# A change to a kernel

A Trainium2 kernel in raw Bass for eight cores. Each change is traced through the code before it is run; then its result is given, and at the end why.

## The inputs

From the reference program:

~~~python
kernel_name = 'mk_adaln_d1_jaxref_2048_d534ad'
def setup_inputs(seed: int = 0):
    np.random.seed(seed)
    _w = jnp.asarray
    def _L0_attn_setup():
        import jax, jax.numpy as jnp
        import numpy as np
        B, S, DIM = (2, 2048, 2048)
        NUM_HEADS, HEAD_DIM, KV_PER = (16, 128, 1)
        NUM_KV = NUM_HEADS * KV_PER
        QKV_OUT = (NUM_HEADS + 2 * NUM_KV) * HEAD_DIM
        key = jax.random.key(seed)
        k1, k2, k3 = jax.random.split(key, 3)
        x = jax.random.normal(k1, (B, S, DIM), dtype=jnp.float32)
        w_qkv = jax.random.normal(k2, (DIM, QKV_OUT), dtype=jnp.float32) * DIM ** (-0.5)
        w_out = jax.random.normal(k3, (NUM_HEADS * HEAD_DIM, DIM), dtype=jnp.float32) * (NUM_HEADS * HEAD_DIM) ** (-0.5)
        return {'x': x, 'w_qkv': w_qkv, 'w_out': w_out}
    _L0_attn_in = _L0_attn_setup()
    def _L0_ffn_setup():
        import jax, jax.numpy as jnp
        import numpy as np
        BLOCK_SIZE = 128
        TOP_K = 16
        key = jax.random.key(seed)
        ks = jax.random.split(key, 6)
        B, S, D = (4, 2048, 2048)
        I, R, NB = (8192, 128, 64)
        s = lambda k, shape, fan_in: jax.random.normal(k, shape, jnp.float32) * (1.0 / np.sqrt(fan_in))
        return {'x': jax.random.normal(ks[0], (B, S, D), jnp.float32), 'gate_w': s(ks[1], (I, D), D), 'up_w': s(ks[2], (I, D), D), 'down_w': s(ks[3], (D, I), I), 'router_w1': s(ks[4], (R, D), D), 'router_w2': s(ks[5], (NB, R), R)}
    _L0_ffn_in = _L0_ffn_setup()
    _L0_c = _w((lambda *s: np.random.randn(*s).astype(np.float32) * 0.05)(8, 2048))
    _L0_wmod = _w((lambda *s: np.random.randn(*s).astype(np.float32) * 0.05)(2048, 6 * 2048) * (2048 ** -0.5))
    _d = {
        "L0_attn_x": _L0_attn_in["x"],
        "L0_attn_w_qkv": _L0_attn_in["w_qkv"],
        "L0_attn_w_out": _L0_attn_in["w_out"],
        "L0_ffn_gate_w": _L0_ffn_in["gate_w"],
        "L0_ffn_up_w": _L0_ffn_in["up_w"],
        "L0_ffn_down_w": _L0_ffn_in["down_w"],
        "L0_ffn_router_w1": _L0_ffn_in["router_w1"],
        "L0_ffn_router_w2": _L0_ffn_in["router_w2"],
        "L0_c": _L0_c,
        "L0_wmod": _L0_wmod,
    }
    _x0 = _d["L0_attn_x"]
    _d["L0_attn_x"] = jax.random.normal(jax.random.fold_in(jax.random.key(seed), 1), (8, 2048, 2048), dtype=_x0.dtype)
    del _x0
    return _d
~~~

## The kernel

This version passes the check below.

~~~python
import numpy as np
import concourse.bass as bass
import concourse.mybir as mybir
from concourse.bass_utils import run_bass_kernel_spmd
F32 = mybir.dt.float32
BF16 = mybir.dt.bfloat16
AF = mybir.ActivationFunctionType
OP = mybir.AluOpType
AX = mybir.AxisListType.X
S, D, NT, NDC, H, I, NB = 2048, 2048, 16, 16, 16, 8192, 64
EXP_BIAS = -12.0
QK_SCALE = 1.0 / 128.0 ** 0.5
NSLOT = H * 32
GRP = 8
NGRP = NB // GRP
class Chain:
    def __init__(self, e, sem):
        self.e, self.sem, self.n = e, sem, 0
    def step(self, ins):
        ins.then_inc(self.sem, 1)
        self.n += 1
    def last(self):
        if self.n:
            self.e.wait_ge(self.sem, self.n)
class Fills:
    def __init__(self):
        self.v, self.q, self.k, self.tr = {}, {}, {}, {}
        self.n = 0
        for s in range(4):
            for t in range(4):
                self.v[0, 4 * s + t] = self.take()
            self.q[0, s] = self.take()
            self.k[0, s] = self.take()
        for s in range(NSLOT):
            if self.has_tr(s):
                self.tr[self.tr_of(s)] = self.take()
            if s % 2 == 0:
                f = self.at(s)
                if f:
                    kind, a, b = f
                    {"v": self.v, "q": self.q, "k": self.k}[kind][a, b] = self.take()
        self.tr[63] = self.take()
    def take(self):
        self.n += 1
        return self.n - 1
    @staticmethod
    def has_tr(s):
        return s % 8 == 2 and s >= 10
    @staticmethod
    def tr_of(s):
        return (s - 10) // 8
    @staticmethod
    def at(s):
        h, r = divmod(s, 32)
        j = r // 2
        if h < 14:
            if j % 2 == 0:
                return "v", h // 2 + 1, (h % 2) * 8 + j // 2
            j //= 2
        elif h == 15 or j >= 8:
            return None
        return ("q" if j < 4 else "k"), h + 1, j % 4
    def w_last(self, w):
        return (self.q if w % 2 == 0 else self.k)[w // 2, 3]
FILL = Fills()
def ffn_round(r):
    first = ((0, 0), (0, 1), (0, 2), (1, 0), (1, 1), (1, 2), (0, 3), (1, 3))
    return first[r] if r < 8 else divmod(r, 4)
BLOCK_END = {}
for _r in range(4 * NB):
    BLOCK_END[ffn_round(_r)[0]] = _r
def build_nc():
    nc = bass.Bass("TRN2", target_bir_lowering=False)
    x_hbm = nc.dram_tensor("x", [S, D], F32, kind="ExternalInput").ap()
    c_h = nc.dram_tensor("c", [1, D], F32, kind="ExternalInput").ap()
    wmod_h = nc.dram_tensor("wmod", [6 * D, D], F32, kind="ExternalInput").ap()
    wqk_h = nc.dram_tensor("wqk", [H * 2 * 128, D], F32, kind="ExternalInput").ap()
    wv_h = nc.dram_tensor("wv", [8 * 128, 2 * D], F32, kind="ExternalInput").ap()
    wout_h = nc.dram_tensor("w_out", [4 * 128, 8192], F32, kind="ExternalInput").ap()
    wgu_h = nc.dram_tensor("wgu", [I, 2 * D], F32, kind="ExternalInput").ap()
    wd_h = nc.dram_tensor("wd", [I, D], F32, kind="ExternalInput").ap()
    r1_h = nc.dram_tensor("r1T", [128, D], F32, kind="ExternalInput").ap()
    r2_h = nc.dram_tensor("r2T", [128, NB], F32, kind="ExternalInput").ap()
    y_hbm = nc.dram_tensor("y", [S, D], F32, kind="ExternalOutput").ap()
    acc_h = nc.dram_tensor("acc", [S, D], F32, kind="Internal").ap()
    vec_h = nc.dram_tensor("vec", [2, D], F32, kind="Internal").ap()
    maskT_h = nc.dram_tensor("maskT", [NB, S], BF16, kind="Internal").ap()
    def alloc(name, shape, dt):
        return nc.alloc_sbuf_tensor(name, shape, dt).ap()
    ident = alloc("ident", [128, 128], BF16)
    identf = alloc("identf", [128, 128], F32)
    r2T = alloc("r2T_sb", [128, NB], F32)
    modv = alloc("modv", [128, 96], F32)
    parts = alloc("parts", [128, 256], F32)
    ca1 = alloc("ca1", [128, 16], F32)
    cb1 = alloc("cb1", [128, 16], F32)
    gcol = alloc("gcol", [128, 32], F32)
    gtmp = alloc("gtmp", [128, 32], F32)
    bnst = alloc("bnst", [128, 24], F32)
    mv = alloc("mv", [128, 32], F32)
    lnt = alloc("lnt", [128, 8], F32)
    rstd = alloc("rstd", [128, 16], F32)
    nmr = alloc("nmr", [128, 16], F32)
    inv4 = alloc("inv4", [128, 8], F32)
    m8 = alloc("m8", [128, 8], F32)
    R1 = alloc("R1", [128, 32768], BF16)
    R2 = alloc("R2", [128, 32768], BF16)
    M = alloc("M", [128, 37952], BF16)
    PS = nc.alloc_psum_tensor("PS", [128, 4096], F32).ap()
    def bank(i):
        return PS[:, 512 * i:512 * (i + 1)]
    def bankb(i):
        return bank(i).bitcast(BF16)
    def mb(byte, n):
        return M[:, byte // 2:byte // 2 + n]
    def mf(byte, n):
        return M[:, byte // 2:byte // 2 + 2 * n].bitcast(F32)
    hT = R1.rearrange("p (c t) -> p c t", c=16)
    combT = R2.rearrange("p (c t) -> p c t", c=16)
    h2T = combT
    x_a = [R2[:, 4096 * j:4096 * (j + 1)].bitcast(F32) for j in range(8)]
    pt = [mb(2048 * j, 1024) for j in range(2)]
    qT = [mb(4096 + 8192 * j, 2048) for j in range(2)]
    kT = [mb(8192 + 8192 * j, 2048) for j in range(2)]
    vv = [mb(20480 + 8256 * j, 4128).rearrange("p (t h j) -> p t h j", t=16, h=2) for j in range(2)]
    cst = [mb(36992 + 1024 * j, 512) for j in range(2)]
    wqk = [mb(39040 + 4096 * j, 2048).rearrange("p (c j) -> p c j", c=16) for j in range(3)]
    wv = [mb(51328 + 8192 * j, 4096).rearrange("p (c j) -> p c j", c=16) for j in range(2)]
    wm = [mb(67712 + 1024 * j, 512) for j in range(4)]
    silu_rep = mb(71808, 2048)
    wm_p = [mb(4096 + 4096 * j, 2048) for j in range(8)]
    c_rep = x_a[7]
    xs = [mf(b, 2048) for b in (51328, 59520, 4096, 20480, 12288)]
    ga_rep = mf(39040, 2048)
    lo = [mb(47232 + 1024 * j, 512) for j in range(4)]
    f32b = [mf(2048 * j, 512) for j in range(2)]
    r1f = xs[4]
    r1hi = mb(67712, 2048).rearrange("p (c j) -> p c j", c=16)
    r1lo = mb(71808, 2048).rearrange("p (c j) -> p c j", c=16)
    rr = mf(32832, 512)
    lg = mf(34880, 256)
    lz = mf(35904, 64)
    lz2 = mf(36160, 64)
    mask_tm = mb(36416, 256)
    mask_fm = mb(36928, 512)[0:64, :]
    wo = [R1[:, 8192 * j:8192 * (j + 1)].rearrange("p (c j) -> p c j", c=16) for j in range(4)]
    gu = [R1[:, 4096 * j:4096 * (j + 1)].rearrange("p (a c j) -> p a c j", a=2, c=16) for j in range(3)]
    hid = R1[:, 16384:32768].rearrange("p (b t) -> p b t", b=GRP)
    mrep = [mb(39040 + 1024 * j, 512) for j in range(8)]
    sil = [mb(28736 + 1024 * j, 512) for j in range(2)]
    um = [mb(30784 + 1024 * j, 512) for j in range(2)]
    wd = [mb(b + 4096 * j, 2048) for b in (4096, 51328) for j in range(4)]
    ys = [mf(20480, 2048), R1[:, 12288:16384].bitcast(F32), mf(67712, 2048)]
    gb_rep = [mf(0, 1024), mf(47232, 1024)]
    def sem(name):
        return nc.alloc_semaphore(name)
    s_gi, s_mk4 = sem("gp_init"), sem("mask_part")
    s_con, s_one, s_c, s_r2 = sem("con"), sem("ones"), sem("c_in"), sem("r2_in")
    s_dv = sem("dve_step")
    s_silu = sem("silu_c")
    s_wmp = [sem(f"wmp_in{j}") for j in range(8)]
    s_wm = [sem(f"wm_in{j}") for j in range(4)]
    s_mod, s_ca1, s_stt = sem("mod"), sem("ca1"), sem("mod_piece")
    s_xa = [sem(f"x_in{j}") for j in range(8)]
    s_var, s_rt, s_ln, s_xh = sem("ln_var"), sem("ln_root"), sem("ln_stat"), sem("xhat")
    s_t, s_ta, s_td = sem("x_tr"), sem("x_ev_act"), sem("x_ev_dve")
    s_wqk = [sem(f"wqk_in{j}") for j in range(3)]
    s_wv = [sem(f"wv_in{j}") for j in range(2)]
    s_u, s_ue = sem("fill_mm"), sem("fill_ev")
    s_s, s_exp, s_pv, s_cst = sem("s_mm"), sem("exp"), sem("pv_mm"), sem("norm")
    s_gc, s_vec, s_ga, s_gb = sem("gate_cols"), sem("vec_out"), sem("ga_in"), sem("gb_in")
    s_cb1 = sem("cb1")
    s_wo = [sem(f"wo_in{j}") for j in range(4)]
    s_r1, s_r1s = sem("r1_in"), sem("r1_split")
    s_op, s_x1 = sem("op_mm"), sem("x1")
    s_xs = [sem(f"xs_in{j}") for j in range(5)]
    s_xo = [sem(f"x1_out{j}") for j in range(5)]
    s_var2, s_rt2, s_ln2, s_xh2 = sem("ln2_var"), sem("ln2_root"), sem("ln2_stat"), sem("xhat2")
    s_t2, s_f, s_hi, s_lo = sem("h2_tr"), sem("h2_f32"), sem("h2_hi"), sem("h2_lo")
    s_z, s_rr, s_lg, s_mk = sem("rz_mm"), sem("rr"), sem("lg_mm"), sem("mask")
    s_mt, s_mf, s_mo = sem("mask_tr"), sem("mask_fm"), sem("mask_out")
    s_mr = [sem(f"mrep_in{j}") for j in range(8)]
    s_gu = [sem(f"gu_in{j}") for j in range(3)]
    s_wd = [sem(f"wd_in{j}") for j in range(8)]
    s_g, s_up, s_si, s_um, s_hid = sem("g_mm"), sem("u_mm"), sem("silu"), sem("um"), sem("hid")
    s_dn, s_y = sem("dn_mm"), sem("y_add")
    s_yi = [sem(f"y_in{j}") for j in range(3)]
    s_yo = [sem(f"y_out{j}") for j in range(3)]
    def pe_fill(e, u, kind, a, b, first, last):
        dst = bank(6 + u % 2)
        if first == 0:
            if u >= 2:
                e.wait_ge(s_ue, u - 1)
            if kind == "v":
                e.wait_ge(s_wv[a % 2], 16 * (a // 2 + 1))
            else:
                w = 2 * a + (kind == "k")
                e.wait_ge(s_wqk[w % 3], 16 * (w // 3 + 1))
        for dc in range(first, last):
            if kind == "v":
                mm = e.matmul(dst[:, 0:256], hT[:, dc, b * 128:(b + 1) * 128], wv[a % 2][:, dc, :],
                              start=(dc == 0), stop=(dc == 15))
            else:
                w = 2 * a + (kind == "k")
                mm = e.matmul(dst, wqk[w % 3][:, dc, :], hT[:, dc, b * 512:(b + 1) * 512],
                              start=(dc == 0), stop=(dc == 15))
        if last == 16:
            mm.then_inc(s_u, 1)
    def pe_head_tr(e, qi):
        u = FILL.tr[qi]
        e.wait_ge(s_ue, u - 1)
        e.wait_ge(s_cst, qi + 1)
        for st in range(4):
            mm = e.matmul(bankb(6 + u % 2)[:, st * 128:(st + 1) * 128],
                          cst[qi % 2][:, st * 128:(st + 1) * 128], ident,
                          start=(st == 0), stop=(st == 3), is_transpose=True)
        mm.then_inc(s_u, 1)
    def pe_x_tr(e, t, strip, dc):
        if t >= 4:
            e.wait_ge(s_ta if t % 2 == 0 else s_td, (t - 4) // 2 + 1)
        for k in range(4):
            i = 4 * strip + k
            if dc == 0:
                e.wait_ge(s_xh, i + 1)
            mm = e.matmul(bank(t % 4)[:, k * 128:(k + 1) * 128], x_a[i % 8][:, dc * 128:(dc + 1) * 128],
                          identf, start=(k == 0), stop=(k == 3), is_transpose=True)
        mm.then_inc(s_t, 1)
    def pe_scores(e, s):
        h, r = divmod(s, 32)
        q, g = divmod(r, 8)
        if s >= 2:
            e.wait_ge(s_exp, s - 1)
        if r == 0:
            e.wait_ge(s_ue, FILL.q[h, 3] + 1)
        if q == 0 and g % 2 == 0:
            e.wait_ge(s_ue, FILL.k[h, g // 2] + 1)
        for k in range(2):
            t = 2 * g + k
            mm = e.matmul(bank(2 * (s % 2) + k), kT[h % 2][:, t * 128:(t + 1) * 128],
                          qT[h % 2][:, q * 512:(q + 1) * 512], start=True, stop=True)
        mm.then_inc(s_s, 1)
    def pe_values(e, s):
        h, r = divmod(s, 32)
        q, g = divmod(r, 8)
        if s % 64 == 0:
            e.wait_ge(s_ue, FILL.v[h // 2, 15] + 1)
        if g == 0 and s:
            e.wait_ge(s_cst, s // 8)
        e.wait_ge(s_exp, s + 1)
        for k in range(2):
            for st in range(4):
                mm = e.matmul(bank(4 + st // 2)[:, (st % 2) * 129:(st % 2) * 129 + 129],
                              pt[s % 2][:, k * 512 + st * 128:k * 512 + (st + 1) * 128],
                              vv[(h // 2) % 2][:, 2 * g + k, h % 2, :],
                              start=(g == 0 and k == 0 and st % 2 == 0), stop=(g == 7 and k == 1),
                              skip_group_check=True)
        mm.then_inc(s_pv, 1)
    def pe_h2_tr(e, s, dc):
        t = 16 * s + dc
        if t >= 2:
            e.wait_ge(s_hi, t - 1)
        else:
            e.wait_ge(s_cst, 64)
        for k in range(4):
            i = 4 * s + k
            if dc == 0:
                e.wait_ge(s_xh2, i + 1)
            mm = e.matmul(bank(4 + t % 2)[:, k * 128:(k + 1) * 128], xs[i % 5][:, dc * 128:(dc + 1) * 128],
                          identf, start=(k == 0), stop=(k == 3), is_transpose=True)
        mm.then_inc(s_t2, 1)
        if dc >= 2:
            pe_router(e, s, dc - 2)
        if dc == 15:
            pe_router(e, s, 14)
            pe_router(e, s, 15)
    def pe_router(e, s, dc):
        t = 16 * s + dc
        if dc == 0:
            if s == 0:
                e.wait_ge(s_r1s, 2)
                e.wait_ge(s_ue, FILL.n)
            else:
                e.wait_ge(s_mf, s)
        e.wait_ge(s_hi, t + 1)
        hi_v = h2T[:, dc, s * 512:(s + 1) * 512]
        e.matmul(bank(6), r1hi[:, dc, :], hi_v, start=(dc == 0), stop=False)
        e.matmul(bank(6), r1lo[:, dc, :], hi_v, start=False, stop=False)
        e.wait_ge(s_lo, t + 1)
        e.matmul(bank(6), r1hi[:, dc, :], lo[t % 4], start=False, stop=(dc == 15)).then_inc(s_z, 1)
    def pe_logits(e, s):
        e.wait_ge(s_rr, s + 1)
        if s == 0:
            e.wait_ge(s_r2, 16)
            e.wait_ge(s_ue, FILL.n)
        else:
            e.wait_ge(s_mk, s)
        for tt in range(4):
            mm = e.matmul(bank(7)[:, tt * 64:(tt + 1) * 64], rr[:, tt * 128:(tt + 1) * 128], r2T,
                          start=True, stop=True, skip_group_check=True)
        mm.then_inc(s_lg, 1)
    def pe_mask_tr(e, s):
        e.wait_ge(s_mk, s + 1)
        for tt in range(4):
            mm = e.matmul(bankb(6)[0:64, tt * 128:(tt + 1) * 128], mask_tm[:, tt * 64:(tt + 1) * 64], ident,
                          start=(tt == 0), stop=(tt == 3), is_transpose=True)
        mm.then_inc(s_mt, 1)
    def pe(e):
        e.wait_ge(s_con, 4)
        t = 0
        for dc in range(NDC):
            for strip in range(2):
                pe_x_tr(e, t, strip, dc)
                t += 1
        u = 0
        for strip in range(4):
            if strip >= 2:
                for dc in range(NDC):
                    pe_x_tr(e, t, strip, dc)
                    t += 1
            done = (32, 32, 48, 64)[strip]
            e.wait_ge(s_ta, done // 2)
            e.wait_ge(s_td, done // 2)
            for k in range(4):
                pe_fill(e, u + k, "v", 0, 4 * strip + k, 0, 16)
            pe_fill(e, u + 4, "q", 0, strip, 0, 16)
            pe_fill(e, u + 5, "k", 0, strip, 0, 16)
            u += 6
        e.wait_ge(s_one, 2)
        pe_scores(e, 0)
        for s in range(NSLOT):
            if s + 1 < NSLOT:
                pe_scores(e, s + 1)
            if FILL.has_tr(s):
                pe_head_tr(e, FILL.tr_of(s))
            f = FILL.at(s - s % 2)
            if f:
                kind, a, b = f
                tile = {"v": FILL.v, "q": FILL.q, "k": FILL.k}[kind][a, b]
                pe_fill(e, tile, kind, a, b, 8 * (s % 2), 8 * (s % 2) + 8)
            pe_values(e, s)
        for i in range(NT):
            for n in range(4):
                k = 4 * i + n
                if k >= 4:
                    e.wait_ge(s_x1, k - 3)
                else:
                    e.wait_ge(s_exp, NSLOT)
                    e.wait_ge(s_wo[n], 16)
                if i % 4 == 0 and n == 0:
                    e.wait_ge(s_ue, FILL.tr[60 + i // 4] + 1)
                for c in range(16):
                    mm = e.matmul(bank(k % 4), combT[:, c, i * 128:(i + 1) * 128], wo[n][:, c, :],
                                  start=(c == 0), stop=(c == 15))
                mm.then_inc(s_op, 1)
                if k == 0:
                    pe_head_tr(e, 63)
                if i >= 4:
                    s = (i - 4) // 4
                    if i % 4 == 0 and n >= 2:
                        for dc in range(8 * n - 16, 8 * n - 8):
                            pe_h2_tr(e, s, dc)
                    if i % 4 == 1 and n == 0:
                        pe_logits(e, s)
                    if i % 4 == 1 and n == 3:
                        pe_mask_tr(e, s)
        for G in range(NGRP):
            for r in range(32 * G, 32 * G + 32):
                b, strip = ffn_round(r)
                if r < 2:
                    e.wait_ge(s_x1, 61 + 2 * r)
                else:
                    e.wait_ge(s_si, r - 1)
                e.wait_ge(s_gu[b % 3], 16 * (b // 3 + 1))
                e.wait_ge(s_hi, 16 * (strip + 1))
                for dc in range(16):
                    mm = e.matmul(bank(2 * (r % 2)), gu[b % 3][:, 0, dc, :],
                                  h2T[:, dc, strip * 512:(strip + 1) * 512],
                                  start=(dc == 0), stop=(dc == 15))
                mm.then_inc(s_g, 1)
                if r < 2:
                    e.wait_ge(s_x1, 62 + 2 * r)
                else:
                    e.wait_ge(s_um, r - 1)
                for dc in range(16):
                    mm = e.matmul(bank(2 * (r % 2) + 1), gu[b % 3][:, 1, dc, :],
                                  h2T[:, dc, strip * 512:(strip + 1) * 512],
                                  start=(dc == 0), stop=(dc == 15))
                mm.then_inc(s_up, 1)
                if 1 <= r <= 4:
                    for dc in range(4 * r - 4, 4 * r):
                        pe_h2_tr(e, 3, dc)
                if r == 5:
                    pe_logits(e, 3)
                if r == 6:
                    pe_mask_tr(e, 3)
            if G == 0:
                e.wait_ge(s_mf, 4)
            for i in range(NT):
                for n in range(4):
                    k = G * 64 + 4 * i + n
                    if k >= 4:
                        e.wait_ge(s_y, k - 3)
                    if i % 4 == 0 and n == 0:
                        e.wait_ge(s_hid, 32 * G + 29 + i // 4)
                    for b in range(GRP):
                        if i == 0 and n == 0:
                            e.wait_ge(s_wd[b], 16 * (G + 1))
                        mm = e.matmul(bank(4 + k % 4), hid[:, b, i * 128:(i + 1) * 128],
                                      wd[b][:, n * 512:(n + 1) * 512], start=(b == 0), stop=(b == GRP - 1))
                    mm.then_inc(s_dn, 1)
    def act_root(e, i, var, root):
        e.wait_ge(var, i + 1)
        e.activation(lnt[:, 1:2], lnt[:, 0:1], AF.Sqrt).then_inc(root, 1)
    def act_xhat(e, i):
        act_root(e, i, s_var, s_rt)
        e.wait_ge(s_ln, i + 1)
        e.activation(x_a[i % 8], x_a[i % 8], AF.Identity, scale=rstd[:, i:i + 1], bias=nmr[:, i:i + 1]
                     ).then_inc(s_xh, 1)
    def act_x_ev(e, t, strip, dc):
        e.wait_ge(s_t, t + 1)
        e.wait_ge(s_ca1, dc + 1)
        e.activation(hT[:, dc, strip * 512:(strip + 1) * 512], bank(t % 4), AF.Identity,
                     scale=ca1[:, dc:dc + 1], bias=modv[:, dc:dc + 1]).then_inc(s_ta, 1)
    def act_xhat2(e, i):
        e.wait_ge(s_ln2, i + 1)
        e.wait_ge(s_xo[i % 5], 16 * (i // 5 + 1))
        e.activation(xs[i % 5], xs[i % 5], AF.Identity, scale=rstd[:, i:i + 1], bias=nmr[:, i:i + 1]
                     ).then_inc(s_xh2, 1)
    def act_hi(e, s, dc):
        t = 16 * s + dc
        e.wait_ge(s_t2, t + 1)
        if t >= 2:
            e.wait_ge(s_lo, t - 1)
        else:
            e.wait_ge(s_cb1, 1)
        e.activation(f32b[t % 2], bank(4 + t % 2), AF.Identity, scale=cb1[:, dc:dc + 1],
                     bias=modv[:, 48 + dc:49 + dc]).then_inc(s_f, 1)
        e.activation(h2T[:, dc, s * 512:(s + 1) * 512], bank(4 + t % 2), AF.Identity,
                     scale=cb1[:, dc:dc + 1], bias=modv[:, 48 + dc:49 + dc]).then_inc(s_hi, 1)
    def act_rr(e, s):
        e.wait_ge(s_z, 16 * (s + 1))
        if s:
            e.wait_ge(s_lg, s)
        e.activation(rr, bank(6), AF.Silu).then_inc(s_rr, 1)
    def act(e):
        e.wait_ge(s_c, 16)
        e.activation(silu_rep, c_rep, AF.Silu).then_inc(s_silu, 1)
        for i in range(8):
            act_xhat(e, i)
        for dc in range(NDC):
            act_x_ev(e, 2 * dc, 0, dc)
        for i in range(8, 12):
            act_xhat(e, i)
        for dc in range(0, 8, 2):
            act_x_ev(e, 32 + dc, 2, dc)
        act_xhat(e, 12)
        for dc in range(8, 16, 2):
            act_x_ev(e, 32 + dc, 2, dc)
        for i in range(13, 16):
            act_xhat(e, i)
        for dc in range(0, 16, 2):
            act_x_ev(e, 48 + dc, 3, dc)
        for s in range(NSLOT):
            e.wait_ge(s_s, s + 1)
            if s >= 2:
                e.wait_ge(s_pv, s - 1)
            else:
                e.wait_ge(s_con, 5)
            e.activation(pt[s % 2], PS[:, 1024 * (s % 2):1024 * (s % 2) + 1024], AF.Exp,
                         bias=gtmp[:, 31:32], scale=QK_SCALE).then_inc(s_exp, 1)
        for i in range(NT):
            if i >= 4 and i % 4 == 0:
                for dc in range(16):
                    act_hi(e, i // 4 - 1, dc)
            act_root(e, i, s_var2, s_rt2)
            if i >= 4 and i % 4 == 0:
                act_rr(e, i // 4 - 1)
            act_xhat2(e, i)
        for r in range(4 * NB):
            if 2 <= r <= 5:
                for dc in range(4 * r - 8, 4 * r - 4):
                    act_hi(e, 3, dc)
            if r == 5:
                act_rr(e, 3)
            e.wait_ge(s_g, r + 1)
            if r >= 2:
                e.wait_ge(s_hid, r - 1)
            e.activation(sil[r % 2], bank(2 * (r % 2)), AF.Silu).then_inc(s_si, 1)
    def dve_var(e, c, i, done):
        c.last()
        c.step(e.bn_aggr(mv[:, 2 * i:2 * i + 2], bnst))
        c.last()
        e.tensor_scalar(lnt[:, 0:1], mv[:, 2 * i + 1:2 * i + 2], 1e-5, None, OP.add).then_inc(done, 1)
    def dve_rstd(e, c, i, var, root, done):
        ve, sd, r0, a, b = (lnt[:, j:j + 1] for j in range(5))
        e.wait_ge(root, i + 1)
        c.step(e.reciprocal(r0, sd))
        c.last()
        e.wait_ge(var, i + 1)
        c.step(e.scalar_tensor_tensor(a, r0, r0, ve, OP.mult, OP.mult))
        c.last()
        c.step(e.tensor_scalar(b, a, -0.5, 1.5, OP.mult, OP.add))
        c.last()
        c.step(e.tensor_mul(rstd[:, i:i + 1], r0, b))
        c.last()
        e.scalar_tensor_tensor(nmr[:, i:i + 1], mv[:, 2 * i:2 * i + 1], -1.0, rstd[:, i:i + 1],
                               OP.mult, OP.mult).then_inc(done, 1)
    def dve_stat(e, c, i):
        xt = x_a[i % 8]
        e.wait_ge(s_xa[i % 8], 16 * (i // 8 + 1))
        if i:
            e.wait_ge(s_ln, i)
        for q in range(4):
            c.step(e.bn_stats(bnst[:, 6 * q:6 * q + 6], xt[:, 512 * q:512 * (q + 1)]))
        dve_var(e, c, i, s_var)
    def dve_x_ev(e, t, strip, dc):
        e.wait_ge(s_t, t + 1)
        e.wait_ge(s_ca1, dc + 1)
        e.tensor_scalar(hT[:, dc, strip * 512:(strip + 1) * 512], bank(t % 4), ca1[:, dc:dc + 1],
                        modv[:, dc:dc + 1], OP.mult, OP.add).then_inc(s_td, 1)
    def dve_fill_ev(e, u, kind, a, b):
        e.wait_ge(s_u, u + 1)
        src = bank(6 + u % 2)
        if kind == "v":
            e.tensor_copy(vv[a % 2][:, b, :, 0:128], src[:, 0:256].rearrange("p (a c) -> p a c", a=2)
                          ).then_inc(s_ue, 1)
        else:
            dst = (qT if kind == "q" else kT)[a % 2]
            e.tensor_copy(dst[:, b * 512:(b + 1) * 512], src).then_inc(s_ue, 1)
    def dve_head_ev(e, qi):
        u = FILL.tr[qi]
        h, q = divmod(qi, 4)
        e.wait_ge(s_u, u + 1)
        e.tensor_copy(combT[:, h, q * 512:(q + 1) * 512], bankb(6 + u % 2)[:, 0:512]).then_inc(s_ue, 1)
    def dve_norm(e, c, qi):
        acc = PS[:, 2048:3072].rearrange("p (b r) -> p b r", b=2)[:, :, 0:258] \
            .rearrange("p b (a j) -> p b a j", a=2)
        iv = inv4[:, 4 * (qi % 2):4 * (qi % 2) + 4].rearrange("p (b a j) -> p b a j", b=2, a=2)
        e.wait_ge(s_pv, 8 * qi + 8)
        if qi >= 2:
            e.wait_ge(s_u, FILL.tr[qi - 2] + 1)
        c.step(e.reciprocal(iv, acc[:, :, :, 128:129]))
        c.last()
        e.tensor_tensor(cst[qi % 2].rearrange("p (b a j) -> p b a j", b=2, a=2), acc[:, :, :, 0:128],
                        iv.to_broadcast([128, 2, 2, 128]), OP.mult).then_inc(s_cst, 1)
    def dve_gates(e, c, g):
        src = modv[:, 32 + 48 * g:48 + 48 * g]
        ta, tb = gtmp[:, 0:16], gcol[:, 16 * g:16 * g + 16]
        c.last()
        c.step(e.tensor_scalar(ta, src, 0.0, 2.0, OP.is_ge, OP.mult))
        c.step(e.scalar_tensor_tensor(tb, src, -1.0, src, OP.mult, OP.max))
        c.last()
        c.step(e.tensor_scalar(ta, ta, -1.0, None, OP.add))
        c.last()
        e.scalar_tensor_tensor(tb, tb, 0.25, ta, OP.max, OP.mult).then_inc(s_gc, 1)
    def dve_x1(e, c, i, n):
        k = 4 * i + n
        if n == 0:
            e.wait_ge(s_xs[i % 5], 16 * (i // 5 + 1))
            if i == 0:
                e.wait_ge(s_ga, 16)
            else:
                e.wait_ge(s_ln2, i)
        e.wait_ge(s_op, k + 1)
        c.step(e.tensor_mul(bank(k % 4), bank(k % 4), ga_rep[:, n * 512:(n + 1) * 512]))
        c.last()
        xn = xs[i % 5][:, n * 512:(n + 1) * 512]
        e.tensor_add(xn, bank(k % 4), xn).then_inc(s_x1, 1)
        e.wait_ge(s_x1, k + 1)
        c.step(e.bn_stats(bnst[:, 6 * n:6 * n + 6], xn))
    def dve_ln2(e, c, i):
        dve_var(e, c, i, s_var2)
        dve_rstd(e, c, i, s_var2, s_rt2, s_ln2)
    def dve_lo(e, s, dc):
        t = 16 * s + dc
        e.wait_ge(s_f, t + 1)
        e.wait_ge(s_hi, t + 1)
        if t >= 4:
            e.wait_ge(s_z, t - 3)
        e.tensor_sub(lo[t % 4], f32b[t % 2], h2T[:, dc, s * 512:(s + 1) * 512]).then_inc(s_lo, 1)
    def dve_top(e, c, s):
        e.wait_ge(s_lg, s + 1)
        if s:
            e.wait_ge(s_mt, s)
        c.step(e.tensor_copy(lg, bank(7)[:, 0:256]))
        for tt in range(4):
            lgt = lg[:, tt * 64:(tt + 1) * 64]
            if tt:
                e.wait_ge(s_mk4, 3 * s + tt)
            elif s:
                e.wait_ge(s_mk, s)
            c.last()
            c.step(e.max(out=m8, in_=lgt))
            c.last()
            c.step(e.match_replace(out=lz, in_to_replace=m8, in_values=lgt, imm_value=-1e30))
            c.last()
            c.step(e.max(out=m8, in_=lz))
            c.last()
            c.step(e.match_replace(out=lz2, in_to_replace=m8, in_values=lz, imm_value=-1e30))
            c.last()
            e.tensor_tensor(mask_tm[:, tt * 64:(tt + 1) * 64], lgt, lz2, OP.not_equal
                            ).then_inc(s_mk4 if tt < 3 else s_mk, 1)
    def dve_mask_fm(e, s):
        e.wait_ge(s_mt, s + 1)
        if s:
            e.wait_ge(s_mo, 16 * s)
        e.tensor_copy(mask_fm, bankb(6)[0:64, 0:512]).then_inc(s_mf, 1)
    def dve_round(e, r):
        e.wait_ge(s_up, r + 1)
        e.wait_ge(s_mr[r % 8], 16 * (r // 8 + 1))
        b, strip = ffn_round(r)
        if r >= 2:
            e.wait_ge(s_hid, r - 1)
        e.tensor_mul(um[r % 2], bank(2 * (r % 2) + 1), mrep[r % 8]).then_inc(s_um, 1)
        e.wait_ge(s_um, r + 1)
        e.wait_ge(s_si, r + 1)
        if r // 32 and r % 32 == 0:
            e.wait_ge(s_dn, 64 * (r // 32))
        e.tensor_mul(hid[:, b % GRP, strip * 512:(strip + 1) * 512], um[r % 2], sil[r % 2]
                     ).then_inc(s_hid, 1)
    def dve(e):
        c = Chain(e, s_dv)
        e.memset(gtmp[:, 31:32], EXP_BIAS).then_inc(s_con, 1)
        e.wait_ge(s_silu, 1)
        t = 0
        for m in range(32):
            dc, half = divmod(m, 2)
            if m % 3 == 0 and m // 3 < 8:
                dve_stat(e, c, m // 3)
            if m % 3 == 1 and m // 3 < 8:
                dve_rstd(e, c, m // 3, s_var, s_rt, s_ln)
            e.wait_ge(s_wmp[m % 8], 16 * (m // 8 + 1))
            e.scalar_tensor_tensor(wm_p[m % 8], wm_p[m % 8], 1.0, silu_rep, OP.mult, OP.mult,
                                   accum_out=modv[:, 16 * half + dc:16 * half + dc + 1]).then_inc(s_mod, 1)
            if half == 1:
                e.wait_ge(s_mod, m + 1)
                e.tensor_scalar(ca1[:, dc:dc + 1], modv[:, 16 + dc:17 + dc], 1.0, None, OP.add
                                ).then_inc(s_ca1, 1)
                if dc >= 11:
                    dve_x_ev(e, 2 * (dc - 11) + 1, 1, dc - 11)
        for dc in range(5, NDC):
            dve_x_ev(e, 2 * dc + 1, 1, dc)
        e.memset(vv[0][:, :, :, 128:129], 1.0).then_inc(s_one, 1)
        e.memset(vv[1][:, :, :, 128:129], 1.0).then_inc(s_one, 1)
        e.wait_ge(s_one, 2)
        u = 0
        for strip in range(4):
            if strip >= 2:
                for dc in range(1, 16, 2):
                    dve_x_ev(e, 16 * strip + dc, strip, dc)
                    if strip == 2 and dc in (5, 13):
                        dve_stat(e, c, 12 + dc // 8)
                    if strip == 2 and dc in (7, 15):
                        dve_rstd(e, c, 12 + dc // 8, s_var, s_rt, s_ln)
            for k in range(4):
                dve_fill_ev(e, u + k, "v", 0, 4 * strip + k)
                if k == 0 and strip < 3:
                    dve_stat(e, c, (8, 10, 14)[strip])
                if k == 1 and strip < 3:
                    dve_rstd(e, c, (8, 10, 14)[strip], s_var, s_rt, s_ln)
                if k == 3 and strip < 3:
                    dve_stat(e, c, (9, 11, 15)[strip])
            dve_fill_ev(e, u + 4, "q", 0, strip)
            if strip < 3:
                dve_rstd(e, c, (9, 11, 15)[strip], s_var, s_rt, s_ln)
            dve_fill_ev(e, u + 5, "k", 0, strip)
            u += 6
        for s in range(NSLOT):
            if s % 2 == 0:
                m = s // 2
                j, q = divmod(m, 4)
                e.wait_ge(s_wm[m % 4], 16 * (m // 4 + 1))
                e.scalar_tensor_tensor(wm[m % 4], wm[m % 4], 1.0, silu_rep[:, q * 512:(q + 1) * 512],
                                       OP.mult, OP.mult, accum_out=parts[:, m:m + 1]).then_inc(s_stt, 1)
            if FILL.has_tr(s):
                dve_head_ev(e, FILL.tr_of(s))
            if s % 2 == 1:
                f = FILL.at(s - 1)
                if f:
                    kind, a, b = f
                    tile = {"v": FILL.v, "q": FILL.q, "k": FILL.k}[kind][a, b]
                    dve_fill_ev(e, tile, kind, a, b)
            if s % 8 == 7:
                dve_norm(e, c, s // 8)
            if s == 128:
                e.wait_ge(s_stt, 64)
                c.step(e.reduce_sum(modv[:, 32:48], parts[:, 0:64].rearrange("p (t k) -> p t k", k=4), axis=AX))
                dve_gates(e, c, 0)
        e.wait_ge(s_stt, 256)
        c.step(e.reduce_sum(modv[:, 48:96], parts[:, 64:256].rearrange("p (t k) -> p t k", k=4), axis=AX))
        dve_gates(e, c, 1)
        e.tensor_scalar(cb1, modv[:, 64:80], 1.0, None, OP.add).then_inc(s_cb1, 1)
        c.last()
        dve_head_ev(e, 63)
        e.wait_ge(s_r1, 16)
        e.tensor_copy(r1hi.rearrange("p c j -> p (c j)"), r1f).then_inc(s_r1s, 1)
        e.wait_ge(s_r1s, 1)
        e.tensor_sub(r1lo.rearrange("p c j -> p (c j)"), r1f, r1hi.rearrange("p c j -> p (c j)")
                     ).then_inc(s_r1s, 1)
        for i in range(NT):
            s = i // 4 - 1
            for n in range(4):
                dve_x1(e, c, i, n)
                if i >= 4 and i % 4 == 0 and n >= 2:
                    for dc in range(8 * n - 16, 8 * n - 8):
                        dve_lo(e, s, dc)
            dve_ln2(e, c, i)
            if i >= 4 and i % 4 == 0:
                dve_top(e, c, s)
            if i >= 5 and i % 4 == 1:
                dve_mask_fm(e, i // 4 - 1)
        for G in range(NGRP):
            for r in range(32 * G, 32 * G + 32):
                if r == 6:
                    dve_top(e, c, 3)
                    dve_mask_fm(e, 3)
                dve_round(e, r)
                if 1 <= r <= 4:
                    for dc in range(4 * r - 4, 4 * r):
                        dve_lo(e, 3, dc)
            if G == 0:
                e.wait_ge(s_gb, 32)
            for i in range(NT):
                k0 = G * 16 + i
                yt = ys[k0 % 3]
                e.wait_ge(s_yi[k0 % 3], 16 * (k0 // 3 + 1))
                for n in range(4):
                    k = 4 * k0 + n
                    bk = bank(4 + k % 4)
                    e.wait_ge(s_dn, k + 1)
                    c.step(e.tensor_mul(bk, bk, gb_rep[n // 2][:, (n % 2) * 512:(n % 2) * 512 + 512]))
                    c.last()
                    yn = yt[:, n * 512:(n + 1) * 512]
                    e.tensor_add(yn, bk, yn).then_inc(s_y, 1)
    def sp_x2(e, i):
        if i >= 5:
            e.wait_ge(s_t2, 16 * ((i - 5) // 4 + 1))
        e.dma_start(xs[i % 5], x_hbm[i * 128:(i + 1) * 128, :]).then_inc(s_xs[i % 5], 16)
    def sp_mask(e, r):
        b, strip = ffn_round(r)
        if r >= 8:
            e.wait_ge(s_hid, r - 7)
        e.dma_start(mrep[r % 8], maskT_h[b:b + 1, strip * 512:(strip + 1) * 512].broadcast_to([128, 512])
                    ).then_inc(s_mr[r % 8], 16)
    def sp_y_load(e, k):
        i = k % 16
        if k >= 3:
            e.wait_ge(s_yo[k % 3], 16 * (k // 3))
        if k >= 16:
            e.wait_ge(s_yo[(k - 16) % 3], 16 * ((k - 16) // 3 + 1))
        e.dma_start(ys[k % 3], acc_h[i * 128:(i + 1) * 128, :]).then_inc(s_yi[k % 3], 16)
    def sp_mask_out(e, s):
        e.wait_ge(s_mf, s + 1)
        e.dma_start(maskT_h[:, s * 512:(s + 1) * 512], mask_fm).then_inc(s_mo, 16)
    def sp(e):
        e.dma_start(c_rep, c_h.broadcast_to([128, D])).then_inc(s_c, 16)
        e.dma_start(r2T, r2_h).then_inc(s_r2, 16)
        for i in range(16):
            if i == 7:
                e.wait_ge(s_silu, 1)
            if i >= 8:
                e.wait_ge(s_t, 31 if i < 12 else 32)
            e.dma_start(x_a[i % 8], x_hbm[i * 128:(i + 1) * 128, :]).then_inc(s_xa[i % 8], 16)
        e.wait_ge(s_gc, 1)
        e.dma_start(vec_h[0:1, :].rearrange("a (k p) -> (a p) k", p=128), gcol[:, 0:16],
                    allow_slow_non_contiguous=True).then_inc(s_vec, 16)
        e.wait_ge(s_u, FILL.v[7, 15] + 1)
        sp_x2(e, 0)
        sp_x2(e, 1)
        e.wait_ge(s_u, FILL.k[15, 3] + 1)
        e.wait_ge(s_vec, 16)
        e.dma_start(ga_rep, vec_h[0:1, :].broadcast_to([128, D])).then_inc(s_ga, 16)
        e.wait_ge(s_pv, 448)
        sp_x2(e, 3)
        e.wait_ge(s_s, 480)
        sp_x2(e, 2)
        e.wait_ge(s_s, 512)
        e.dma_start(r1f, r1_h).then_inc(s_r1, 16)
        e.wait_ge(s_gc, 2)
        e.dma_start(vec_h[1:2, :].rearrange("a (k p) -> (a p) k", p=128), gcol[:, 16:32],
                    allow_slow_non_contiguous=True).then_inc(s_vec, 16)
        e.wait_ge(s_r1s, 2)
        sp_x2(e, 4)
        for i in range(NT):
            e.wait_ge(s_x1, 4 * (i + 1))
            e.dma_start(acc_h[i * 128:(i + 1) * 128, :], xs[i % 5]).then_inc(s_xo[i % 5], 16)
            if i >= 4 and i % 4 == 0:
                for j in range(i + 1, min(i + 5, NT)):
                    sp_x2(e, j)
            if i >= 5 and i % 4 == 1:
                sp_mask_out(e, i // 4 - 1)
        e.wait_ge(s_mo, 48)
        for r in range(6):
            sp_mask(e, r)
        e.wait_ge(s_vec, 32)
        e.wait_ge(s_z, 64)
        e.wait_ge(s_lo, 64)
        e.wait_ge(s_hi, 64)
        for hf in range(2):
            e.dma_start(gb_rep[hf], vec_h[1:2, hf * 1024:(hf + 1) * 1024].broadcast_to([128, 1024])
                        ).then_inc(s_gb, 16)
        sp_mask_out(e, 3)
        e.wait_ge(s_mo, 64)
        for j in range(5):
            e.wait_ge(s_xo[j], 16 * ((NT - 1 - j) // 5 + 1))
        e.wait_ge(s_t2, 64)
        e.wait_ge(s_op, 64)
        for r in range(6, 12):
            sp_mask(e, r)
        for G in range(NGRP):
            for r in range(max(12, 32 * G), 32 * G + 32):
                sp_mask(e, r)
            for i in range(NT):
                k = G * 16 + i
                if G == 0 and i == 0:
                    sp_y_load(e, 0)
                    sp_y_load(e, 1)
                e.wait_ge(s_y, 4 * (k + 1))
                dst = acc_h if G < NGRP - 1 else y_hbm
                e.dma_start(dst[i * 128:(i + 1) * 128, :], ys[k % 3]).then_inc(s_yo[k % 3], 16)
                if k + 2 < 16 * NGRP:
                    sp_y_load(e, k + 2)
        for j in range(3):
            e.wait_ge(s_yo[j], 16 * len([k for k in range(16 * NGRP) if k % 3 == j]))
    def gp_wqk(e, w):
        if w >= 3:
            e.wait_ge(s_u, FILL.w_last(w - 3) + 1)
        e.dma_start(wqk[w % 3].rearrange("p c j -> p (c j)"), wqk_h[w * 128:(w + 1) * 128, :]
                    ).then_inc(s_wqk[w % 3], 16)
    def gp_wv(e, p):
        if p >= 2:
            e.wait_ge(s_u, FILL.v[p - 2, 15] + 1)
        e.dma_start(wv[p % 2].rearrange("p c j -> p (c j)"), wv_h[p * 128:(p + 1) * 128, :]
                    ).then_inc(s_wv[p % 2], 16)
    def gp_wm(e, m):
        if m >= 4:
            e.wait_ge(s_stt, m - 3)
        j, q = divmod(m, 4)
        n = 32 + j
        e.dma_start(wm[m % 4], wmod_h[n * 128:(n + 1) * 128, q * 512:(q + 1) * 512]).then_inc(s_wm[m % 4], 16)
    def gp_gu(e, b):
        if b >= 3:
            e.wait_ge(s_up, BLOCK_END[b - 3] + 1)
        e.dma_start(gu[b % 3].rearrange("p a c j -> p (a c j)"), wgu_h[b * 128:(b + 1) * 128, :]
                    ).then_inc(s_gu[b % 3], 16)
    def gp(e):
        e.memset(ident, 0.0).then_inc(s_gi, 1)
        e.memset(identf, 0.0).then_inc(s_gi, 1)
        e.wait_ge(s_gi, 2)
        e.affine_select(out=ident, in_=ident, compare_op=OP.not_equal, fill=1.0, base=0,
                        pattern=[[-1, 128]], channel_multiplier=1).then_inc(s_con, 2)
        e.affine_select(out=identf, in_=identf, compare_op=OP.not_equal, fill=1.0, base=0,
                        pattern=[[-1, 128]], channel_multiplier=1).then_inc(s_con, 2)
        for m in range(32):
            if m >= 8:
                e.wait_ge(s_mod, m - 7)
            dc, half = divmod(m, 2)
            n = 16 * half + dc
            e.dma_start(wm_p[m % 8], wmod_h[n * 128:(n + 1) * 128, :]).then_inc(s_wmp[m % 8], 16)
            if m == 27:
                gp_wv(e, 0)
        gp_wqk(e, 0)
        gp_wqk(e, 1)
        gp_wqk(e, 2)
        gp_wv(e, 1)
        for m in range(4):
            gp_wm(e, m)
        for s in range(0, NSLOT, 2):
            if s % 16 == 0 and s // 16 + 3 < 32:
                gp_wqk(e, s // 16 + 3)
            if s % 64 == 0 and s // 64 + 2 < 8:
                gp_wv(e, s // 64 + 2)
            if s % 4 == 0 and 14 * 32 + 16 <= s < 14 * 32 + 32:
                if s == 14 * 32 + 16:
                    e.wait_ge(s_u, FILL.k[15, 3] + 1)
                n = (s - 14 * 32 - 16) // 4
                e.dma_start(wo[n].rearrange("p c j -> p (c j)"), wout_h[n * 128:(n + 1) * 128, :]
                            ).then_inc(s_wo[n], 16)
            if s // 2 + 4 < 256:
                gp_wm(e, s // 2 + 4)
        e.wait_ge(s_op, 61)
        gp_gu(e, 0)
        e.wait_ge(s_op, 62)
        gp_gu(e, 1)
        gp_gu(e, 2)
        for b in range(NB):
            G, j = divmod(b, GRP)
            if j == 0:
                if G:
                    e.wait_ge(s_dn, 64 * G)
                else:
                    e.wait_ge(s_t2, 64)
            e.dma_start(wd[j], wd_h[b * 128:(b + 1) * 128, :]).then_inc(s_wd[j], 16)
            if b + 3 < NB:
                gp_gu(e, b + 3)
    with nc.Block() as block:
        @block.tensor
        def _(e):
            pe(e)
        @block.scalar
        def _(e):
            act(e)
        @block.vector
        def _(e):
            dve(e)
        @block.sync
        def _(e):
            sp(e)
        @block.gpsimd
        def _(e):
            gp(e)
    return nc
_CACHE = {}
def _get_nc():
    if "nc" not in _CACHE:
        _CACHE["nc"] = build_nc()
    return _CACHE["nc"]
def kernel(**inputs):
    nc = _get_nc()
    def arr(name):
        return np.asarray(inputs[name], dtype=np.float32)
    x = np.ascontiguousarray(arr("L0_attn_x"))
    c_all = np.ascontiguousarray(arr("L0_c"))
    w = arr("L0_attn_w_qkv").reshape(16, 128, 3, 16, 128)
    wqk = w[:, :, 0:2].transpose(3, 2, 1, 0, 4)
    wv = w[:, :, 2].reshape(16, 128, 8, 256).transpose(2, 1, 0, 3)
    wo = arr("L0_attn_w_out").reshape(16, 128, 4, 512).transpose(2, 1, 0, 3)
    g = arr("L0_ffn_gate_w").reshape(64, 128, 16, 128).transpose(0, 3, 2, 1)
    u = arr("L0_ffn_up_w").reshape(64, 128, 16, 128).transpose(0, 3, 2, 1)
    shared = {
        "wmod": np.ascontiguousarray(arr("L0_wmod").T),
        "wqk": np.ascontiguousarray(wqk).reshape(16 * 2 * 128, 2048),
        "wv": np.ascontiguousarray(wv).reshape(1024, 4096),
        "w_out": np.ascontiguousarray(wo).reshape(512, 8192),
        "wgu": np.ascontiguousarray(np.stack([g, u], axis=2)).reshape(8192, 4096),
        "wd": np.ascontiguousarray(arr("L0_ffn_down_w").T),
        "r1T": np.ascontiguousarray(arr("L0_ffn_router_w1").reshape(128, 16, 128).transpose(2, 1, 0)
                                    ).reshape(128, 2048),
        "r2T": np.ascontiguousarray(arr("L0_ffn_router_w2").T),
    }
    per_core = []
    for core in range(8):
        m = dict(shared)
        m["x"] = np.ascontiguousarray(x[core])
        m["c"] = np.ascontiguousarray(c_all[core:core + 1])
        per_core.append(m)
    res = run_bass_kernel_spmd(nc, per_core, core_ids=list(range(8)))
    return np.stack([res.results[i]["y"] for i in range(8)], axis=0)
~~~

## The check

Each version is built for the chip and then run in the instruction-level simulator with its race detector on. The run must end, and the outputs must be finite and agree with the reference within bounds. A version can fail by a data race, a semaphore race, a deadlock, NaN or inf, wrong values, a read of memory that it has not written, or a refusal by the build. The simulator fills memory that was never written with NaN and refuses most reads of bytes that still belong to an earlier tile.

## Change 1, to the kernel above

~~~diff
--- before.py
+++ after.py
@@ -216,15 +216,44 @@
                           start=(st == 0), stop=(st == 3), is_transpose=True)
         mm.then_inc(s_u, 1)
     def pe_x_tr(e, t, strip, dc):
-        if t >= 4:
-            e.wait_ge(s_ta if t % 2 == 0 else s_td, (t - 4) // 2 + 1)
+        if t >= 32:
+            bk = t % 4
+            if t >= 36:
+                if t % 2 == 0:
+                    e.wait_ge(s_ta, 32 + (t - 36) // 2 + 1)
+                else:
+                    e.wait_ge(s_td, (t - 36) // 2 + 1)
+            elif t >= 34:
+                e.wait_ge(s_ue, 4)
+            else:
+                e.wait_ge(s_ta, 32)
+        else:
+            bk = t % 2
+            if t >= 2:
+                e.wait_ge(s_ta, t - 1)
         for k in range(4):
             i = 4 * strip + k
             if dc == 0:
                 e.wait_ge(s_xh, i + 1)
-            mm = e.matmul(bank(t % 4)[:, k * 128:(k + 1) * 128], x_a[i % 8][:, dc * 128:(dc + 1) * 128],
+            mm = e.matmul(bank(bk)[:, k * 128:(k + 1) * 128], x_a[i % 8][:, dc * 128:(dc + 1) * 128],
                           identf, start=(k == 0), stop=(k == 3), is_transpose=True)
         mm.then_inc(s_t, 1)
+    def pe_first_fills(e, dc):
+        if dc == 0:
+            e.wait_ge(s_wv[0], 16)
+            e.wait_ge(s_wqk[0], 16)
+            e.wait_ge(s_wqk[1], 16)
+        e.wait_ge(s_ta, 2 * dc + 1)
+        for k in range(4):
+            mm = e.matmul(bank(2 + k // 2)[:, (k % 2) * 256:(k % 2) * 256 + 256],
+                          hT[:, dc, k * 128:(k + 1) * 128], wv[0][:, dc, :],
+                          start=(dc == 0 and k % 2 == 0), stop=(dc == 15), skip_group_check=True)
+            if dc == 15:
+                mm.then_inc(s_u, 1)
+        for k in range(2):
+            mm = e.matmul(bank(4 + k), wqk[k][:, dc, :], hT[:, dc, 0:512], start=(dc == 0), stop=(dc == 15))
+            if dc == 15:
+                mm.then_inc(s_u, 1)
     def pe_scores(e, s):
         h, r = divmod(s, 32)
         q, g = divmod(r, 8)
@@ -311,20 +340,23 @@
             for strip in range(2):
                 pe_x_tr(e, t, strip, dc)
                 t += 1
-        u = 0
-        for strip in range(4):
+            if dc:
+                pe_first_fills(e, dc - 1)
+        pe_first_fills(e, 15)
+        u = 6
+        for strip in range(1, 4):
             if strip >= 2:
                 for dc in range(NDC):
                     pe_x_tr(e, t, strip, dc)
                     t += 1
-            done = (32, 32, 48, 64)[strip]
-            e.wait_ge(s_ta, done // 2)
-            e.wait_ge(s_td, done // 2)
+                e.wait_ge(s_td, 8 * (strip - 1))
+            e.wait_ge(s_ta, (0, 32, 40, 48)[strip])
             for k in range(4):
                 pe_fill(e, u + k, "v", 0, 4 * strip + k, 0, 16)
             pe_fill(e, u + 4, "q", 0, strip, 0, 16)
             pe_fill(e, u + 5, "k", 0, strip, 0, 16)
             u += 6
+        e.wait_ge(s_ue, 24)
         e.wait_ge(s_one, 2)
         pe_scores(e, 0)
         for s in range(NSLOT):
@@ -419,8 +451,21 @@
     def act_x_ev(e, t, strip, dc):
         e.wait_ge(s_t, t + 1)
         e.wait_ge(s_ca1, dc + 1)
-        e.activation(hT[:, dc, strip * 512:(strip + 1) * 512], bank(t % 4), AF.Identity,
+        e.activation(hT[:, dc, strip * 512:(strip + 1) * 512], bank(t % 4 if t >= 32 else t % 2), AF.Identity,
                      scale=ca1[:, dc:dc + 1], bias=modv[:, dc:dc + 1]).then_inc(s_ta, 1)
+    def act_fill_ev(e, strip, j):
+        u = 6 * strip + j
+        e.wait_ge(s_u, u + 1)
+        if strip:
+            src = bank(6 + u % 2)
+        else:
+            src = bank((2, 2, 3, 3, 4, 5)[j])[:, 256 * (j % 2) if j < 4 else 0:]
+        if j < 4:
+            e.activation(vv[0][:, 4 * strip + j, :, 0:128], src[:, 0:256].rearrange("p (a c) -> p a c", a=2),
+                         AF.Copy).then_inc(s_ue, 1)
+        else:
+            dst = (qT if j == 4 else kT)[0]
+            e.activation(dst[:, strip * 512:(strip + 1) * 512], src, AF.Copy).then_inc(s_ue, 1)
     def act_xhat2(e, i):
         e.wait_ge(s_ln2, i + 1)
         e.wait_ge(s_xo[i % 5], 16 * (i // 5 + 1))
@@ -447,19 +492,31 @@
         e.activation(silu_rep, c_rep, AF.Silu).then_inc(s_silu, 1)
         for i in range(8):
             act_xhat(e, i)
-        for dc in range(NDC):
-            act_x_ev(e, 2 * dc, 0, dc)
-        for i in range(8, 12):
-            act_xhat(e, i)
+        for t in range(32):
+            act_x_ev(e, t, t % 2, t // 2)
+        for j in range(6):
+            act_fill_ev(e, 0, j)
+        for j in range(4):
+            act_fill_ev(e, 1, j)
+        act_xhat(e, 8)
+        act_fill_ev(e, 1, 4)
+        act_xhat(e, 9)
+        act_fill_ev(e, 1, 5)
+        act_xhat(e, 10)
+        act_xhat(e, 11)
         for dc in range(0, 8, 2):
             act_x_ev(e, 32 + dc, 2, dc)
         act_xhat(e, 12)
         for dc in range(8, 16, 2):
             act_x_ev(e, 32 + dc, 2, dc)
-        for i in range(13, 16):
-            act_xhat(e, i)
+        for j in range(6):
+            act_fill_ev(e, 2, j)
+            if 1 <= j <= 3:
+                act_xhat(e, 12 + j)
         for dc in range(0, 16, 2):
             act_x_ev(e, 48 + dc, 3, dc)
+        for j in range(6):
+            act_fill_ev(e, 3, j)
         for s in range(NSLOT):
             e.wait_ge(s_s, s + 1)
             if s >= 2:
@@ -636,35 +693,22 @@
                 e.wait_ge(s_mod, m + 1)
                 e.tensor_scalar(ca1[:, dc:dc + 1], modv[:, 16 + dc:17 + dc], 1.0, None, OP.add
                                 ).then_inc(s_ca1, 1)
-                if dc >= 11:
-                    dve_x_ev(e, 2 * (dc - 11) + 1, 1, dc - 11)
-        for dc in range(5, NDC):
-            dve_x_ev(e, 2 * dc + 1, 1, dc)
         e.memset(vv[0][:, :, :, 128:129], 1.0).then_inc(s_one, 1)
         e.memset(vv[1][:, :, :, 128:129], 1.0).then_inc(s_one, 1)
         e.wait_ge(s_one, 2)
-        u = 0
-        for strip in range(4):
-            if strip >= 2:
-                for dc in range(1, 16, 2):
-                    dve_x_ev(e, 16 * strip + dc, strip, dc)
-                    if strip == 2 and dc in (5, 13):
-                        dve_stat(e, c, 12 + dc // 8)
-                    if strip == 2 and dc in (7, 15):
-                        dve_rstd(e, c, 12 + dc // 8, s_var, s_rt, s_ln)
-            for k in range(4):
-                dve_fill_ev(e, u + k, "v", 0, 4 * strip + k)
-                if k == 0 and strip < 3:
-                    dve_stat(e, c, (8, 10, 14)[strip])
-                if k == 1 and strip < 3:
-                    dve_rstd(e, c, (8, 10, 14)[strip], s_var, s_rt, s_ln)
-                if k == 3 and strip < 3:
-                    dve_stat(e, c, (9, 11, 15)[strip])
-            dve_fill_ev(e, u + 4, "q", 0, strip)
-            if strip < 3:
-                dve_rstd(e, c, (9, 11, 15)[strip], s_var, s_rt, s_ln)
-            dve_fill_ev(e, u + 5, "k", 0, strip)
-            u += 6
+        for i in range(8, 12):
+            dve_stat(e, c, i)
+            dve_rstd(e, c, i, s_var, s_rt, s_ln)
+        for dc in range(1, 16, 2):
+            dve_x_ev(e, 32 + dc, 2, dc)
+            if dc == 7:
+                dve_stat(e, c, 12)
+                dve_rstd(e, c, 12, s_var, s_rt, s_ln)
+        for i in range(13, 16):
+            dve_stat(e, c, i)
+            dve_rstd(e, c, i, s_var, s_rt, s_ln)
+        for dc in range(1, 16, 2):
+            dve_x_ev(e, 48 + dc, 3, dc)
         for s in range(NSLOT):
             if s % 2 == 0:
                 m = s // 2
@@ -857,10 +901,10 @@
             dc, half = divmod(m, 2)
             n = 16 * half + dc
             e.dma_start(wm_p[m % 8], wmod_h[n * 128:(n + 1) * 128, :]).then_inc(s_wmp[m % 8], 16)
-            if m == 27:
+            if m == 11:
                 gp_wv(e, 0)
-        gp_wqk(e, 0)
-        gp_wqk(e, 1)
+                gp_wqk(e, 0)
+                gp_wqk(e, 1)
         gp_wqk(e, 2)
         gp_wv(e, 1)
         for m in range(4):
~~~

### Trace

1. The diff, hunk by hunk.
 - `pe_x_tr`: for t < 32 it uses banks 0 and 1 with one wait on `s_ta`; for t >= 32 it uses banks 0 to 3 with new thresholds on `s_ta`, `s_td` and `s_ue`.
 - `pe_first_fills` is new: v tiles in banks 2 and 3, q in bank 4, k in bank 5. It reads `wv[0]`, `wqk[0..1]` and `hT`, and increments `s_u`.
 - `pe`: first fills are interleaved with transposes; the strip loop starts at 1 with u = 6; a wait `s_ue` >= 24 is added.
 - `act_x_ev` changes its bank; `act_fill_ev` is new and writes `vv[0]`, `qT[0]`, `kT[0]`, and `s_ue`.
 - `act`: reordered, taking over strip 1 evictions and the first 24 fill evictions.
 - `dve`: loses those evictions; stats and rstd are regrouped.
 - `gp`: `wv[0]`, `wqk[0]`, `wqk[1]` load at m == 11.

2. Early transposes. PE issues t = 2*dc + strip. ACT runs `act_x_ev(e, t, t % 2, t // 2)`, the same numbering. At t=2 PE waits `s_ta` >= 1, which is t=0, the last user of bank 0. At t=17 it waits 16, which is t=15. At t=31 it waits 30, which is t=29. Bank reuse is ordered.

3. Late transposes. t=32 and 33 wait `s_ta` >= 32, so banks 0 and 1 are drained. t=34 waits `s_ue` >= 4, so the four v tiles have left banks 2 and 3. t=36 waits 33, which is ACT's t=32; t=37 waits `s_td` 1, which is DVE's t=33. t=48 waits 39, which is t=44 (32 + 7). t=63 waits `s_td` 14, which is t=59. The counts agree, and the strip waits (`s_td` 8 and 16, `s_ta` 40 and 48) equal the totals.

4. Are the early weight loads safe beside `wm_p`? `wm_p` covers bytes 4096 to 36864. `wqk[0]` and `wqk[1]` cover 39040 to 47232, and `wv[0]` covers 51328 to 59520. They do not meet. `pe_first_fills(0)` waits for all three loads, and m == 11 needs only `s_mod` >= 4 from DVE, which does not wait on PE there.

5. Can ACT overwrite live `wm_p` bytes? `qT[0]`, `kT[0]` and `vv[0]` lie over `wm_p`. Before `act_fill_ev(e, 0, 0)` ACT has passed `s_ca1` >= 16, and DVE increments that after `e.wait_ge(s_mod, m + 1)` with m = 31. All 32 products are complete, so this closes. The DVE memset of column 128 of `vv[0]` and ACT's columns 0:128 touch different elements; PE waits on both `s_one` and `s_ue`.

6. Accumulation bits in packed v banks. Bank 2 at dc=0: k=0 has `start=(dc == 0 and k % 2 == 0)` true and clears the bank; k=1 has start false, finds its bits clear and overwrites. From dc=1 on, both add. The Trainium skill's PSUM page names exactly this idiom for groups in disjoint columns. Values are right.

7. `hT` reads in the first fills: `e.wait_ge(s_ta, 2 * dc + 1)` covers t = 2*dc, the strip 0 tile of that dc. At dc=15 it asks for 31, the eviction of t=30. This is enough for data.

8. Evictions of the first fills. At dc=15 each of the four v matmuls carries `mm.then_inc(s_u, 1)`: k=0 gives 1, k=1 gives 2, k=2 gives 3, k=3 gives 4. ACT's `act_fill_ev(0, 0)` waits `e.wait_ge(s_u, u + 1)`, that is 1, then reads `bank((2, 2, 3, 3, 4, 5)[j])`, columns 0:256 of bank 2. Is the k=1 matmul at dc=15 finished by then? It writes `bank(2 + k // 2)`, bank 2 again, columns 256:512, on all 128 partitions, and it is issued after the matmul that raised `s_u` to 1. Nothing ACT has waited on includes it: `s_u` >= 1 covers k=0 only, and `s_t` >= 32 covers transposes issued before it. PE in turn has no wait between k=0 and k=1. So a ScalarE read of bank 2 and a TensorE write of bank 2 are unordered.

9. The same happens at j=2: `s_u` >= 3 covers k=2, while k=3 still writes bank 3. Do disjoint columns help? The PSUM page says a collision goes by bank and 32-partition quadrant, even at disjoint columns, and that it must be guarded by semaphore. Does the time order happen to hide it? PE starts dc=15 once `s_ta` is 31, while ACT still has t=31's 512-column activation ahead of its first fill read. Four matmuls of 256 columns may well be over first. That is timing, not an ordering, so a detector that follows semaphores still meets the conflict, whereas one looking only at bytes or elapsed time would not.

10. Fill tiles 6 to 23. u=6 waits `s_ue` >= 5, and bank 6 had no earlier user; u=8 waits 7, which is u=6 evicted. One tile per bank, so the problem of step 8 does not recur there.

11. `s_ue` now has two incrementers: ACT for 24, then DVE. PE waits `s_ue` >= 24 before any later fill, and DVE's first later increment needs `s_u` >= 25, so the handover is ordered.

12. Deadlock. ACT's `act_xhat(8)` needs DVE's stat 8, which follows the memsets and needs `s_t` >= 31 for the load; PE supplies it early. DVE's stat 12 follows t=39, and PE needs only `s_ta` 34 and `s_td` 2 for t=38 and 39. xhat 13 and 14 sit before `act_fill_ev(2, 3)`; DVE reaches their stats after t=47 without needing that fill. No cycle appears. DVE's stat then rstd order, with the wait on `s_ln`, protects `lnt` and `bnst`.

13. Operands: ACT reads fp32 PSUM and writes bf16 SBUF with Copy, which ScalarE supports. Values, slots and counts hold up elsewhere. The one fault found is the pair of packed v banks, where the semaphore released per half lets ACT read bank 2 or 3 while PE has an unordered write to it. The forecast is a PSUM bank conflict; the doubt is that the halves have disjoint bytes and probable timing separates them.

Verdict before the run: it fails with a data race (chance of passing: 34 in 100).

### Result

The version failed with a data race.

~~~text
PsumBankConflict: PSUM bank conflict (core 0): Activation READ(PS) and the earlier PE WRITE(PS) both use PSUM bank 2, partitions 0-31, and nothing orders them: the earlier instruction is PE instruction #220 and engine Activation is only synchronized with PE instructions through #219.
Prior Instruction I-323 :  PE Matmult out=[dt.float32@PS_set+1280:[[4096, 128], [1, 256]]] in=[dt.bfloat16@M_set+29504:[[37952, 128], [1, 256]], dt.bfloat16@R1_set+30848:[[32768, 128], [1, 128]]] start_tensor_calc=False stop_tensor_calc=True tile_size=(128, 128) tile_position=(0, 0)  update:S[fill_mm]++1
Current Instruction I-27532 : ACT Activation out=[dt.bfloat16@M_set+10240:[[37952, 128], [129, 2], [1, 128]]] in=[dt.float32@PS_set+1024:[[4096, 128], [1, 256]], 0, 1, 0] func=ActivationFunctionType.Copy  update:S[fill_ev]++1
~~~

## Trying a fix

Step 8 found this fault: I-323, PE #220, is the k=1 matmul at dc=15 writing `PS` from 1280. ACT's I-27532 reads from 1024, ordered only through #219, k=0. Step 9 gives its twin in bank 3. Each first read needs its bank's second increment.

~~~diff
--- before.py
+++ after.py
@@ -456,5 +456,5 @@
     def act_fill_ev(e, strip, j):
         u = 6 * strip + j
-        e.wait_ge(s_u, u + 1)
+        e.wait_ge(s_u, u + 2 if u in (0, 2) else u + 1)
         if strip:
             src = bank(6 + u % 2)
~~~

The reads of tiles 0 and 2 now wait for `s_u` 2 and 4, so both halves of each bank are written first. PE raises all six counts without waiting for any fill eviction, so no deadlock arises, and the totals of `s_u` and `s_ue` stay unchanged. The remaining risk is a hidden fault: the handover of `s_ue`, or column 128 of `vv[0]`, which DVE writes beside ACT's columns. Chance of passing: 88 in 100.

The patched version passed the check.

The run confirms that waits of 2 and 4 for tiles 0 and 2 order both packed banks; the patched version was not run on a chip. It cures the fault and gives up only the overlap that was the fault: evicting a first half while PE writes the second. The increments in `pe_first_fills` are another place to mend. The passing run also met neither risk that the forecast named.

## Why change 1 failed

The rule is in the Trainium skill's PSUM page: two engines may not touch one bank and quadrant at once, disjoint columns included, so a bank must be guarded by semaphore. TensorE matmuls complete in order, so the later increment also covers the earlier half.

A chip would be harmed whenever the two overlap: the page gives `PSUM_COLLISION` and wrong data. Before the change each of these tiles had a bank to itself, `bank(6 + u % 2)`.

The trace in hindsight. The forecast was right, and step 8 decided it.

Step 9 states as fact what the code does not guarantee: "ACT still has t=31's 512-column activation ahead". That activation needs only `s_t` 32 and `s_ca1` 16. PE raises `s_t` to 32 before `pe_first_fills(e, 14)` and its six matmuls, so ACT may be past t=31 and already waiting on `s_u` when dc=15 starts. The comfort from timing was therefore a guess.

The result settles the open doubt: the checker follows semaphores per bank, and disjoint columns do not excuse the pair.

To carry over. When several accumulation tiles are packed into one PSUM bank and each signals separately, check that every read is ordered against every matmul into the same bank and quadrants, not just into its own columns. The reader may wait for the last matmul into the bank, as here, or the later matmuls may wait for the read.
